# A change to a kernel

A Trainium2 kernel in raw Bass. Each change is traced through the code before it is run; then its result is given, and at the end why.

## The inputs

The reference program's inputs, by name, type and shape:

~~~text
x: float32 [16, 64, 512]
ctx_1024: float32 [16, 1601, 512]
L0_xattn_Wq1: float32 [512, 512]
L0_xattn_Wk1: float32 [512, 512]
L0_xattn_Wv1: float32 [512, 512]
L0_xattn_Wq2: float32 [512, 512]
L0_xattn_Wk2: float32 [512, 512]
L0_xattn_Wv2: float32 [512, 512]
L0_xattn_fc1_w: float32 [512, 512]
L0_xattn_fc1_b: float32 [512]
L0_xattn_fc2_w: float32 [512, 512]
L0_xattn_fc2_b: float32 [512]
L0_xattn_ln1_g: float32 [512]
L0_xattn_ln1_b: float32 [512]
L0_xattn_ln2_g: float32 [512]
L0_xattn_ln2_b: float32 [512]
L0_xattn_ln3_g: float32 [512]
L0_xattn_ln3_b: float32 [512]
L0_attn_W_in: float32 [1536, 512]
L0_attn_conv_w: float32 [768, 4]
L0_attn_conv_b: float32 [768]
L0_attn_W_gates: float32 [1536, 768]
L0_attn_b_gates: float32 [1536]
L0_attn_forget_base: float32 [768]
L0_attn_W_out: float32 [512, 768]
L0_ffn_gate_w: float32 [8, 512]
L0_ffn_gate_proj_w: float32 [8, 1024, 512]
L0_ffn_up_proj_w: float32 [8, 1024, 512]
L0_ffn_down_proj_w: float32 [8, 512, 1024]
~~~

## The kernel

This version passes the check below. Parts that the changes do not touch are left out, as marked.

~~~python
from contextlib import ExitStack
import concourse.bass as bass
from concourse import mybir
from concourse.alu_op_type import AluOpType as ALU
ACT = mybir.ActivationFunctionType
# ... lines 6 to 11 stand in the diff
T = B * S
NT = T // P
DC = D // P
SK = 1601
KT = SK // P
TAIL = SK - KT * P
KB = KT // 4
HID = 768
HC = HID // P
NE, TOPK, FF = 8, 2, 1024
FC = FF // P
CAP = int(1.25 * T / NE)
SLOTS = TOPK * CAP
NS = -(-SLOTS // P)
LAST = SLOTS - (NS - 1) * P
TRASH = NE * SLOTS
# ... lines 28 to 34 stand in the diff
    g += [("t0", i) for i in range(NT)]
    g += [("gt", c, h) for h in range(2) for c in range(DC)]
    g += [("e", h) for h in range(2)]
    g += [("v", i) for i in range(NT)]
    g += [("len", h) for h in range(2)]
    g += [("m2", c) for c in range(DC)]
# ... lines 41 to 57 left out
def perceiver_program(nc, a, out):
    with ExitStack() as ctx:
        def sb(name, shape, dt=F32):
            return ctx.enter_context(nc.sbuf_tensor(name, shape, dt))
        def sem(name):
            return ctx.enter_context(nc.semaphore(name))
        ps = ctx.enter_context(nc.psum_tensor("ps", [P, 8, 512], F32))
        group_at = {name: (g % 8, g // 8) for g, name in enumerate(dense_groups())}
        filled = [sem(f"filled{k}") for k in range(8)]
        evacuated = [sem(f"evacuated{k}") for k in range(8)]
        def bank(*g):
            return ps[:, group_at[g][0], :]
# ... lines 70 to 73 left out
        def wait_filled(eng, *g):
            eng.wait_ge(filled[group_at[g][0]], group_at[g][1] + 1)
        def wait_evacuated(eng, *g):
            eng.wait_ge(evacuated[group_at[g][0]], group_at[g][1] + 1)
        def signals_filled(ins, *g):
# ... lines 79 to 87 stand in the diff
        kidx_self = sb("kidx_self", [P, P])
        sel = sb("sel", [P, P])
        tri = sb("tri", [P, P])
        ones = sb("ones", [P, P])
        lnw = sb("lnw", [P, 7, D])
# ... lines 93 to 106 left out
        convb = sb("convb", [P, HC])
        bgate = sb("bgate", [P, 2 * HC])
        fbase = sb("fbase", [P, HC])
        lac = sb("lac", [P, 8, HC])
# ... lines 111 to 114 left out
        top8 = sb("top8", [P, NT, 8])
        topi = sb("topi", [P, NT, 8], U32)
        oh = sb("oh", [P, NT * TOPK, NE])
        rk = sb("rk", [P, NT * TOPK, NE])
        rt = sb("rt", [P, 8, NT * TOPK])
# ... lines 120 to 127 stand in the diff
                n *= x
            assert off + n <= BIG, (off, shape)
            v = big[:, off:off + n]
# ... lines 131 to 169 stand in the diff
        consts_in, lnw_in, wq1_in, wq2_in, wv1_in = map(sem, ("consts_in", "lnw_in", "wq1_in", "wq2_in", "wv1_in"))
        wv2_in, fc_in, win_in, wga_in, wout_in = map(sem, ("wv2_in", "fc_in", "win_in", "wga_in", "wout_in"))
        zero_set, xs_zeroed, consts_set = sem("zero_set"), sem("xs_zeroed"), sem("consts_set")
        ln_stats, ln_mv, ln_veps, ln_rstd, ln_norm, ln_gain, ln_out = map(
# ... lines 174 to 184 stand in the diff
        rt_shift, rt_exp, rt_step, oh_done, idx_done = map(sem, ("rt_shift", "rt_exp", "rt_step", "oh_done", "idx_done"))
        scattered = sem("scattered")
        wgu_in, wd_in = [sem(f"wgu_in{j}") for j in range(2)], [sem(f"wd_in{j}") for j in range(2)]
        xe_in = [sem(f"xe_in{j}") for j in range(2)]
        xt_done, xt_evac, gu_done, silu_done, hid_done, y_done, y_evac = map(
            sem, ("xt_done", "xt_evac", "gu_done", "silu_done", "hid_done", "y_done", "y_evac"))
        y_out = [sem(f"y_out{j}") for j in range(2)]
        y_all = sem("y_all")
        yg_in = [sem(f"yg_in{j}") for j in range(2)]
        mix_step, out_ready, out_done = map(sem, ("mix_step", "out_ready", "out_done"))
        LAC_STEPS = 2 + 3 + 2 + 2 * (ATANH_TERMS - 2) + 4
        block = ctx.enter_context(nc.Block())
        @block.sync
        def _(sp):
            def load(dst, src, signal):
                sp.dma_start(dst, src).then_inc(signal, 16)
            def weights(dst, src, signal):
                load(dst, src.rearrange("(c p) n -> p c n", p=P), signal)
            x_rows = a["x"].rearrange("(i p) d -> p i d", p=P)
            load(xr[:, 0:2, :], x_rows[:, 0:2, :], x_in[0])
            weights(wq1T, a["wq1T"], wq1_in)
            weights(wk1T, a["wk1T"], wq1_in)
            for j in range(1, 4):
                load(xr[:, 2 * j:2 * j + 2, :], x_rows[:, 2 * j:2 * j + 2, :], x_in[j])
            for t, name in ((ident, "ident"), (own, "own"), (cmask, "cmask"), (kidx_self, "kidx_self"),
                            (sel, "sel"), (tri, "tri"), (ones, "ones"), (convw, "convw"), (fc1b, "fc1b"),
                            (convb, "convb"), (bgate, "bgate"), (fbase, "fbase"), (gwT, "gwT"),
                            (slot_at, "slot_at"), (eidx, "eidx")):
                load(t[:], a[name], consts_in)
            load(kidx[0:S, 0:SK], a["kidx"], consts_in)
            weights(wv1, a["wv1"], wv1_in)
            weights(wq2T, a["wq2T"], wq2_in)
# ... lines 217 to 249 stand in the diff
                weights(wg[j], one, wgu_in[j])
                one = a["w_up"][bass.ds(n, 1), :, :].rearrange("o d f -> (o d) f")
                weights(wu[j], one, wgu_in[j])
            def load_down(n, j):
                one = a["w_down"][bass.ds(n, 1), :, :].rearrange("o f d -> (o f) d")
                weights(wd[j], one, wd_in[j])
            def load_rows(n, j):
                rows = xs[bass.ds(n * SLOTS, SLOTS), :]
                load(xe[j][:, 0:NS - 1, :], rows[0:(NS - 1) * P, :].rearrange("(s p) d -> p s d", p=P), xe_in[j])
                load(xe[j][0:LAST, NS - 1, :], rows[(NS - 1) * P:SLOTS, :], xe_in[j])
            for c in range(HC):
                for h in range(2):
                    wait_filled(sp, "ig", c, h)
# ... lines 263 to 268 stand in the diff
            load_rows(0, 0)
            load_rows(1, 1)
            with sp.Fori(0, NE // 2 - 1) as i:
                for j in range(2):
                    sp.wait_ge(xt_done, NS * (i * 2 + (j + 1)))
                    load_rows(i * 2 + (2 + j), j)
                    sp.wait_ge(gu_done, 2 * FC * (i * 2 + (j + 1)))
                    load_expert(i * 2 + (2 + j), j)
                    sp.wait_ge(y_done, NS * (i * 2 + (j + 1)))
                    load_down(i * 2 + (2 + j), j)
            out_rows = out.rearrange("(i p) d -> p i d", p=P)
            for i in range(NT):
                sp.wait_ge(out_ready, i + 1)
                sp.dma_start(out_rows[:, i, :], xr[:, i, :]).then_inc(out_done, 16)
            sp.wait_ge(out_done, 16 * NT)
        @block.tensor
        def _(pe):
            def product(g, cols, pairs):
                wait_bank_free(pe, *g)
                for k, (lhsT, rhs) in enumerate(pairs):
                    mm = nc.tensor.matmul(bank(*g)[:, 0:cols], lhsT, rhs, start=(k == 0), stop=(k == len(pairs) - 1))
                signals_filled(mm, *g)
            def transpose_rows(g, rows):
                wait_bank_free(pe, *g)
                for c in range(DC):
                    mm = nc.tensor.transpose(bank(*g)[:, c * P:(c + 1) * P], rows[:, c * P:(c + 1) * P], ident[:])
# ... lines 295 to 313 left out
            for h in range(2):
# ... lines 315 to 317 left out
                for q in range(4):
                    for d in range(DC):
                        mm = nc.tensor.matmul(bank("e", h)[:, q * P:(q + 1) * P], gT[:, d, tok(4 * h + q)],
# ... lines 321 to 335 left out
            for i in range(NT):
                wait_evacuated(pe, "pt", i)
                wait_evacuated(pe, "v", i)
                product(("z", i), 512, [(sT[:, i, :], vv[:, i, :])])
# ... lines 340 to 342 left out
            for c in range(DC):
                wait_evacuated(pe, "m2", c)
            for h in range(2):
                for i in range(4 * h, 4 * h + 4):
                    wait_evacuated(pe, "t1", i)
                for c in range(DC):
                    product(("q", c, h), 512, [(m2[:, d, tok(c)], hT[:, d, half(h)]) for d in range(DC)])
# ... lines 350 to 403 stand in the diff
                        mm = nc.tensor.matmul(dst, src, ident[0:S, 0:S], start=True, stop=True)
# ... lines 405 to 436 stand in the diff
                product(("z2", i), 512, [(qT[:, d, tok(i)], wv2[:, d, :]) for d in range(DC)])
            for i in range(NT):
                pe.wait_ge(ln_out, NT + i + 1)
                transpose_rows(("t2", i), hr[:, i, :])
            pe.wait_ge(fc_in, 32)
            for h in range(2):
                for i in range(4 * h, 4 * h + 4):
                    wait_evacuated(pe, "t2", i)
                for c in range(DC):
                    product(("f1", c, h), 512, [(fc1[:, d, tok(c)], hT[:, d, half(h)]) for d in range(DC)])
# ... lines 447 to 461 left out
            pe.wait_ge(wga_in, 16)
            pe.wait_ge(conv_done, HC)
# ... lines 464 to 470 left out
            for i in range(NT):
                pe.wait_ge(gated, HC * (i // 4 + 1))
# ... lines 473 to 477 left out
            for i in range(NT):
                wait_evacuated(pe, "t5", i)
                for d in range(DC):
                    mm = nc.tensor.matmul(bank("lg")[:, i * NE:(i + 1) * NE], hT[:, d, tok(i)], gwT[:, d, :],
# ... lines 482 to 485 left out
            W = TOPK * NE
            for i in range(NT):
                for k in range(i + 1):
                    mm = nc.tensor.matmul(bank("rk")[:, i * W:(i + 1) * W], (tri if k == i else ones)[:],
# ... lines 490 to 494 left out
            def transpose_slots(n, j, s, first=False):
                if s == 0:
                    pe.wait_ge(xe_in[j], n["half"] * 32 + 32)
                if not (first and s == 0):
                    pe.wait_ge(xt_evac, n["n"] * NS + s)
                m = slots(s)
                for d in range(DC):
                    dst, src = ps[:, 7, d * m:(d + 1) * m], xe[j][0:m, s, d * P:(d + 1) * P]
                    if d == 0 and m == LAST:
                        mm = nc.tensor.matmul(dst, src, ident[0:m, 0:m], start=True, stop=True)
                    else:
                        mm = nc.tensor.transpose(dst, src, ident[0:m, 0:m])
                mm.then_inc(xt_done, 1)
            def expert(n, j, nxt, first=False, last=False):
                pe.wait_ge(wgu_in[j], n["half"] * 32 + 32)
                pe.wait_ge(xt_evac, n["n"] * NS + NS)
                for f in range(FC):
                    if not (first and f < 2):
                        pe.wait_ge(hid_done, n["n"] * FC + (f - 1))
                    for w, k in ((wg, 0), (wu, 2)):
                        for d in range(DC):
                            mm = nc.tensor.matmul(ps[:, k + f % 2, 0:SLOTS], w[j][:, d, f * P:(f + 1) * P],
                                                  xeT[j][:, d, :], start=(d == 0), stop=(d == DC - 1))
                        mm.then_inc(gu_done, 1)
# ... lines 519 to 521 left out
                for s in range(NS):
                    if not first:
                        pe.wait_ge(y_evac, n["n"] * NS + (s - NS + 1))
                    for f in range(FC):
                        if s == 0:
                            pe.wait_ge(hid_done, n["n"] * FC + (f + 1))
                        m = slots(s)
                        mm = nc.tensor.matmul(ps[0:m, 4 + s, :], hid[j][:, f, s * P:s * P + m], wd[j][:, f, :],
                                              start=(f == 0), stop=(f == FC - 1))
                    mm.then_inc(y_done, 1)
# ... lines 532 to 542 left out
        def _(act):
# ... lines 544 to 559 left out
            for h in range(2):
                act.wait_ge(sa_shift, h + 1)
                hs = slice(4 * h, 4 * h + 4)
                nc.scalar.activation(sP[:, hs, :], sP[:, hs, :], ACT.Exp, scale=SCALE).then_inc(sa_exp, 1)
            for c in range(2, DC):
                copy_out(m2[:, c, :], bank("m2", c), ("m2", c))
            for i in range(NT):
                copy_out(sT[:, i, :], bank("pt", i)[:, 0:P], ("pt", i))
            for i in range(NT):
                transposed_out("t1", i)
            for h in range(2):
                for c in range(DC):
                    copy_out(qT[:, c, h * 512:(h + 1) * 512], bank("q", c, h), ("q", c, h))
# ... lines 573 to 585 stand in the diff
                                     accum_out=s_cnt[:, j, 6:7]).then_inc(exp_done, 1)
            def step(n, b, jn, jb, first=False, last=False):
# ... lines 588 to 605 stand in the diff
                for c in range(DC):
                    wait_filled(act, "f1", c, h)
                    signals_evacuated(nc.scalar.activation(f1T[:, c, h * 512:(h + 1) * 512], bank("f1", c, h),
                                                           ACT.Relu, bias=fc1b[:, c:c + 1]), "f1", c, h)
            act.wait_ge(lac_step, 2)
# ... lines 611 to 613 left out
            for c in range(HC):
# ... lines 615 to 618 left out
            for c in range(HC):
                for h in range(2):
                    wait_filled(act, "ga", c, h)
# ... lines 622 to 629 left out
            for c in range(HC):
                for h in range(2):
                    wait_evacuated(act, "fg", c, h)
                nc.scalar.activation(alp[:, c, :], alp[:, c, :], ACT.Exp, scale=lac[:, 7, c:c + 1]).then_inc(alpha_done, 1)
            for c in range(HC):
                act.wait_ge(square_done, c + 1)
                nc.scalar.activation(bet[c], bet[c], ACT.Sqrt, bias=consts[:, 1:2], scale=-1.0).then_inc(beta_done, 1)
# ... lines 637 to 648 left out
            def silus(n, first=False):
                for f in range(FC):
                    act.wait_ge(gu_done, n * (2 * FC) + (2 * f + 1))
                    if not (first and f < 2):
                        act.wait_ge(hid_done, n * FC + (f - 1))
                    nc.scalar.activation(sg[f % 2], ps[:, f % 2, 0:SLOTS], ACT.Silu).then_inc(silu_done, 1)
            def slots_out(n, j, s):
                m = P if s < NS - 1 else LAST
                act.wait_ge(xt_done, n * NS + (s + 1))
                nc.scalar.copy(xeT[j][:, :, s * P:s * P + m],
                               ps[:, 7, 0:DC * m].rearrange("p (c m) -> p c m", m=m)).then_inc(xt_evac, 1)
            def expert(n, j, first=False, last=False):
                for f in range(FC):
                    act.wait_ge(gu_done, n * (2 * FC) + (2 * f + 1))
                    if not (first and f < 2):
                        act.wait_ge(hid_done, n * FC + (f - 1))
                    nc.scalar.activation(sg[f % 2], ps[:, f % 2, 0:SLOTS], ACT.Silu).then_inc(silu_done, 1)
# ... lines 666 to 675 left out
        def _(dve):
            V = nc.vector
            def norm_stats(L, i, src):
                n = L * NT + i + 1
                V.bn_stats(stats[:, i, :], src).then_inc(ln_stats, 1)
                dve.wait_ge(ln_stats, n)
                V.bn_aggr(mv[:, i, :], stats[:, i, :]).then_inc(ln_mv, 1)
            def norm_apply(L, i, src):
                dve.wait_ge(ln_rstd, L * NT + i + 1)
                V.tensor_scalar(hr[:, i, :], src, mv[:, i, 0:1], rstd[:, i:i + 1],
                                ALU.subtract, ALU.mult).then_inc(ln_norm, 1)
# ... lines 687 to 704 left out
            for h in range(2):
# ... lines 706 to 709 left out
                V.tensor_reduce(cnt[:, hs[h]], ne[:, hs[h], :], AX_X, ALU.add).then_inc(sa_cnt, 1)
            for h in range(2):
# ... lines 712 to 715 left out
                V.tensor_tensor(onel[:, hs[h]], rlen[:, hs[h]], lens[:, hs[h]], ALU.mult).then_inc(sa_step, 1)
# ... lines 717 to 721 left out
                V.tensor_tensor(sP[:, hs[h], :], sP[:, hs[h], :], bc(mx[:, hs[h]]), ALU.subtract).then_inc(sa_shift, 1)
            for h in range(2):
# ... lines 724 to 726 left out
                chained(V.tensor_tensor(rinv[:, hs[h]], rinv[:, hs[h]], onel[:, hs[h]], ALU.mult))
                V.tensor_tensor(sP[:, hs[h], :], sP[:, hs[h], :], bc(rinv[:, hs[h]]), ALU.mult).then_inc(sa_prob, 1)
            added = [0]
            def residual(name, i, into):
                wait_filled(dve, name, i)
                ins = V.tensor_tensor(into, into, bank(name, i), ALU.add)
                signals_evacuated(ins, name, i)
                wait_evacuated(dve, name, i)
            for i in range(NT):
                residual("z", i, hr[:, i, :])
                norm_stats(1, i, hr[:, i, :])
                if i:
# ... lines 739 to 755 stand in the diff
                                ALU.add, accum_out=s_cnt[0:1, j, 0:1]).then_inc(cnt_done, 1)
# ... lines 757 to 763 stand in the diff
                dve.wait_ge(sm_step, b * 9 + 3)
                V.tensor_tensor(c[:, j, 3:4], c[:, j, 1:2], c[:, j, 2:3], ALU.mult).then_inc(sm_step, 1)
            def shift_max(b, j):
                c = s_cnt
                V.tensor_tensor_reduce(es[j][0:S, :], es[j][0:S, :], kpad[0:S, :], 1.0, -3e38, ALU.add, ALU.max,
                                       c[:, j, 4:5]).then_inc(sm_step, 1)
                dve.wait_ge(sm_step, b * 9 + 5)
                V.tensor_scalar(c[:, j, 5:6], c[:, j, 4:5], -SCALE, None, ALU.mult).then_inc(sm_step, 1)
            def normalise(b, j):
                c = s_cnt
                dve.wait_ge(exp_done, b + 1)
                V.reciprocal(c[:, j, 7:8], c[:, j, 6:7]).then_inc(sm_step, 1)
                dve.wait_ge(sm_step, b * 9 + 7)
                V.tensor_tensor(c[:, j, 7:8], c[:, j, 7:8], c[:, j, 3:4], ALU.mult).then_inc(sm_step, 1)
                dve.wait_ge(sm_step, b * 9 + 8)
                V.tensor_scalar(es[j][0:S, :], es[j][0:S, :], c[:, j, 7:8], None, ALU.mult).then_inc(sm_step, 1)
            def values_out(b, j):
                dve.wait_ge(pt_done, b * 2 + 1)
                V.tensor_copy(pts[:, 0:8, :], ps[:, 6, :].rearrange("p (t q) -> p t q", q=S)).then_inc(pt_evac, 1)
                dve.wait_ge(pt_done, b * 2 + 2)
# ... lines 784 to 814 stand in the diff
                norm_stats(2, i, hr[:, i, :])
                if i:
                    norm_apply(2, i - 1, hr[:, i - 1, :])
            norm_apply(2, NT - 1, hr[:, NT - 1, :])
            lsteps = [0]
# ... lines 820 to 823 left out
            lac_chained(V.tensor_scalar(lac[:, 1, :], fbase[:], -1.0, None, ALU.mult))
# ... lines 825 to 829 left out
            V.tensor_tensor(lac[:, 3, :], lac[:, 2, :], lac[:, 2, :], ALU.mult).then_inc(lac_step, 1)
# ... lines 831 to 837 left out
            V.tensor_scalar(lac[:, 5, :], fbase[:], 0.0, -8.0, ALU.max, ALU.mult).then_inc(lac_step, 1)
# ... lines 839 to 843 left out
            for i in range(NT):
                residual("f2", i, hr[:, i, :])
                V.tensor_tensor(hr[:, i, :], hr[:, i, :], lnw[:, 6, :], ALU.add).then_inc(res_half, 1)
# ... lines 847 to 851 left out
            for i in range(NT):
                dve.wait_ge(ln_out, 2 * NT + i + 1)
                V.tensor_tensor(xr[:, i, :], xr[:, i, :], hr[:, i, :], ALU.add).then_inc(res_sum, 1)
# ... lines 855 to 859 left out
            for c in range(HC):
                src = raw[c % 2].rearrange("p (b s) -> p b s", s=S)
                dst = xhc[:, c, :].rearrange("p (b s) -> p b s", s=S)
                for h in range(2):
                    wait_evacuated(dve, "xh", c, h)
                V.tensor_scalar(xhc[:, c, :], raw[c % 2], convw[:, c, 3:4], convb[:, c:c + 1],
                                ALU.mult, ALU.add).then_inc(conv_step, 1)
# ... lines 867 to 872 left out
            for c in range(HC):
                dve.wait_ge(alpha_done, c + 1)
                V.tensor_tensor(bet[c], alp[:, c, :], alp[:, c, :], ALU.mult).then_inc(square_done, 1)
                dve.wait_ge(square_done, c + 1)
                V.memset(alp[:, c, :].rearrange("p (b s) -> p b s", s=S)[:, :, 0:1], 0.0).then_inc(alpha_reset, 1)
            for h in range(2):
                for c in range(HC):
                    k = h * HC + c
                    cols = slice(h * 512, (h + 1) * 512)
# ... lines 882 to 942 left out
            def expert(n, j, half, first=False):
                for f in range(FC):
                    dve.wait_ge(gu_done, n * (2 * FC) + (2 * f + 2))
                    dve.wait_ge(silu_done, n * FC + (f + 1))
                    V.tensor_tensor(hid[j][:, f, :], sg[f % 2], ps[:, 2 + f % 2, 0:SLOTS], ALU.mult).then_inc(hid_done, 1)
                for s in range(NS):
                    dve.wait_ge(y_done, n * NS + (s + 1))
# ... lines 950 to 952 left out
                    V.tensor_copy(ye[j][0:m, s, :], ps[0:m, 4 + s, :]).then_inc(y_evac, 1)
# ... lines 954 to 958 left out
            for i in range(NT):
                dve.wait_ge(yg_in[i % 2], 32 * (i // 2 + 1))
                for k in range(TOPK):
                    V.scalar_tensor_tensor(xr[:, i, :], yg[i % 2][:, k, :], rt[:, 1, TOPK * i + k:TOPK * i + k + 1],
                                           xr[:, i, :], ALU.mult, ALU.add).then_inc(mix_step if k == 0 else out_ready, 1)
# ... lines 964 to 966 left out
        def _(pool):
            G = nc.gpsimd
            G.memset(consts[:, 0:1], -0.5).then_inc(consts_set, 1)
            G.memset(consts[:, 1:2], 1.0 + 1e-6).then_inc(consts_set, 1)
            G.memset(zeros, 0.0).then_inc(zero_set, 1)
            pool.wait_ge(zero_set, 1)
            pool.dma_start(xs[0:TRASH, :].rearrange("(r p) d -> p r d", p=P),
                           zeros.unsqueeze(1).to_broadcast([P, TRASH // P, D])).then_inc(xs_zeroed, 16)
            pool.wait_ge(consts_set, 2)
            def norm_scale(L, i):
                n = L * NT + i + 1
                pool.wait_ge(ln_mv, n)
                G.tensor_scalar(veps[:, i:i + 1], mv[:, i, 1:2], EPS, None, ALU.add).then_inc(ln_veps, 1)
                pool.wait_ge(ln_veps, n)
                G.tensor_tensor(rstd[:, i:i + 1], veps[:, i:i + 1], consts[:, 0:1], ALU.pow).then_inc(ln_rstd, 1)
            def gain_and_bias(L, i):
                w = 2 * (L - 1)
                pool.wait_ge(ln_norm, L * NT + i + 1)
                G.tensor_tensor(hr[:, i, :], hr[:, i, :], lnw[:, w, :], ALU.mult).then_inc(ln_gain, 1)
                pool.wait_ge(ln_gain, (L - 1) * NT + i + 1)
                G.tensor_tensor(hr[:, i, :], hr[:, i, :], lnw[:, w + 1, :], ALU.add).then_inc(ln_out, 1)
# ... lines 988 to 993 left out
                    gain_and_bias(L, NT - 1)
            norms(0, False)
            pool.wait_ge(lnw_in, 16)
            norms(1, True)
            for h in range(2):
# ... lines 999 to 1013 stand in the diff
            norms(5, False)
            pool.wait_ge(idx_done, 2)
            pool.wait_ge(ln_norm, 6 * NT)
            pool.wait_ge(xs_zeroed, 16)
            for i in range(NT):
                for k in range(TOPK):
                    G.indirect_dma_start(xs, bass.IndirectOffsetOnAxis(scat[:, TOPK * i + k:TOPK * i + k + 1], 0),
                                         hr[:, i, :], None).then_inc(scattered, 16)
            def store(n, j):
                pool.wait_ge(y_evac, n * NS + NS)
                rows = ys[bass.ds(n * SLOTS, SLOTS), :]
                pool.dma_start(rows[0:(NS - 1) * P, :].rearrange("(s p) d -> p s d", p=P),
                               ye[j][:, 0:NS - 1, :]).then_inc(y_out[j], 16)
                pool.dma_start(rows[(NS - 1) * P:SLOTS, :], ye[j][0:LAST, NS - 1, :]).then_inc(y_out[j], 16)
# ... lines 1028 to 1040 left out
def kernel(**inputs):
# ... lines 1042 to 1046 left out
    def cols(w, n):
        return np.ascontiguousarray(w.reshape(n, P).T)
    rows, keys = np.arange(P)[:, None], np.arange(P)[None, :]
# ... lines 1050 to 1052 left out
    kidx = np.concatenate([(np.arange(P)[None, :] * KT + np.arange(KT)[:, None]).reshape(-1), np.arange(KT * P, SK)])
# ... lines 1054 to 1081 left out
~~~

## The check

Each version is built for the chip and then run in the instruction-level simulator with its race detector on. The run must end, and the outputs must be finite and agree with the reference within bounds. A version can fail by a data race, a semaphore race, a deadlock, NaN or inf, wrong values, a read of memory that it has not written, or a refusal by the build. The simulator fills memory that was never written with NaN and refuses most reads of bytes that still belong to an earlier tile.

## Change 1, to the kernel above

~~~diff
--- before.py
+++ after.py
@@ -6,6 +6,7 @@
 AX_X = mybir.AxisListType.X
 F32 = mybir.dt.float32
 U32 = mybir.dt.uint32
+F32R = mybir.dt.float32r
 I16 = mybir.dt.int16
 P = 128
 B, S, D = 16, 64, 512
@@ -28,7 +29,7 @@
 EPS = 1e-5
 SCALE = float((D // 16) ** -0.5)
 NEG = -1e38
-CB = 3
+CB = 2
 ATANH_TERMS = 9
 def dense_groups():
     g = [("m1", c) for c in range(DC)]
@@ -79,9 +80,11 @@
             ins.then_inc(filled[group_at[g][0]], 1)
         def signals_evacuated(ins, *g):
             ins.then_inc(evacuated[group_at[g][0]], 1)
+        BIG = 39016
+        base = -(-nc.sbuf_base // 32) * 32
+        big = sb("big", [P, BIG])
         xr = sb("xr", [P, NT, D])
         hr = sb("hr", [P, NT, D])
-        hT = sb("hT", [P, DC, T])
         ident = sb("ident", [P, P])
         own = sb("own", [P, P])
         cmask = sb("cmask", [P, P])
@@ -120,8 +123,6 @@
         scat = sb("scat", [P, NT * TOPK], U32)
         gath = sb("gath", [P, NT * TOPK], U32)
         s_cnt = sb("s_cnt", [S, CB, 8])
-        BIG = 34920
-        big = sb("big", [P, BIG])
         def at(off, *shape):
             n = 1
             for x in shape:
@@ -131,39 +132,47 @@
             if len(shape) == 2:
                 v = v.rearrange("p (a b) -> p a b", b=shape[1])
             return v
+        def rounded(name, off, *shape):
+            n = 1
+            for x in shape:
+                n *= x
+            assert off + n <= BIG, (off, shape)
+            return nc.alloc_sbuf_tensor_at(name, [P, *shape], F32R, offset=base + 4 * off)
+        HT = 34920
+        hT = at(HT, DC, T)
         wq1T, wk1T, m1 = at(6656, DC, D), at(8704, DC, D), at(10752, DC, D)
-        wq2T, wk2T, gT = at(12800, DC, D), at(14848, DC, D), at(16896, DC, T)
-        wv1, sP, m2, vv = at(20992, DC, D), at(23040, NT, P), at(24064, DC, D), at(26112, NT, D)
-        ne, pad, sT = at(6656, NT, P), at(7680, NT, P), at(16896, NT, P)
-        zeros = at(33316, D)
+        wq2T, wk2T, gT = at(12800, DC, D), at(14848, DC, D), at(27712, DC, T)
+        wv1, sP, m2, vv = at(31808, DC, D), at(33856, NT, P), at(21504, DC, D), at(17408, NT, D)
+        ne, pad, sT = at(6656, NT, P), at(7680, NT, P), at(8704, NT, P)
+        zeros = at(24300, D)
         CW = (KT + 1) * D
         cbuf = [at(j * CW, KT + 1, D) for j in range(CB)]
-        cT = [hT[:, :, 0:512], hT[:, :, 512:1024]]
-        qT = at(19968, DC, T)
-        es = [at(24064 + j * SK, SK) for j in range(CB)]
-        pts = at(28867, KT + 1, S)
-        qs = [at(29699 + j * 256, DC, S) for j in range(CB)]
-        kidx, wv2, kpad = at(30467, 801).bitcast(I16), at(31268, DC, D), at(33316, SK)
-        fc1, fc2, f1T = at(6656, DC, D), at(8704, DC, D), at(24064, DC, T)
-        wga, win, alp = at(0, HC, 2 * HID), at(13312, DC, 2 * HID), at(13312, HC, T)
-        xhc, gel = at(19456, HC, T), at(25600, HC, T)
-        bet = [at(9216 + c * T, T) if c < 4 else at(31744 + (c - 4) * T, T) for c in range(HC)]
-        wout = hT[:].rearrange("p c t -> p (c t)")[:, 0:HC * D].rearrange("p (c d) -> p c d", d=D)
+        qT = at(13312, DC, T)
+        es = [at(17408 + j * (SK + 1), SK) for j in range(CB)]
+        pts = at(20612, KT + 1, S)
+        qs = [rounded(f"qs{j}", 21448 + j * DC * P, DC, P) for j in range(CB)]
+        qf = [at(31808 + j * 256, DC, S) for j in range(CB)]
+        osb = at(22472, D)
+        kpad, kidx, wv2 = at(23240, SK), at(24848, 801).bitcast(I16), at(25656, DC, D)
+        cT = [[rounded(f"cT{j}{part}", (HT, 27712)[j] + part * DC * 512, DC, 512) for part in range(2)]
+              for j in range(2)]
+        fc1, fc2, f1T = at(0, DC, D), at(2048, DC, D), at(17408, DC, T)
+        wout, wga, win, alp = at(0, HC, D), at(4096, HC, 2 * HID), at(27712, DC, 2 * HID), at(27712, HC, T)
+        xhc, gel = at(13312, HC, T), at(19456, HC, T)
+        bet = [at(o, T) for o in (25600, 26624, 33856, HT, HT + 1024, HT + 2048)]
         hflat = hr[:].rearrange("p i d -> p (i d)")
         raw = [hflat[:, j * T:(j + 1) * T] for j in range(2)]
         sgi = [hflat[:, 2 * T + j * 512:2 * T + (j + 1) * 512] for j in range(2)]
         EW = 2 * DC * FF + FC * D
-        wg = [at(j * EW, DC, FF) for j in range(2)]
-        wu = [at(j * EW + DC * FF, DC, FF) for j in range(2)]
-        wd = [at(j * EW + 2 * DC * FF, FC, D) for j in range(2)]
-        hid = [at(2 * EW + j * FC * SLOTS, FC, SLOTS) for j in range(2)]
-        ye = [at(29696 + j * NS * D, NS, D) for j in range(2)]
+        wg = [at(3072 + j * EW, DC, FF) for j in range(2)]
+        wu = [at(3072 + j * EW + DC * FF, DC, FF) for j in range(2)]
+        wd = [at(3072 + j * EW + 2 * DC * FF, FC, D) for j in range(2)]
+        hid = [at(27648 + j * FC * SLOTS, FC, SLOTS) for j in range(2)]
+        ye = [at(j * NS * D, NS, D) for j in range(2)]
         yg = [at(32768 + j * 2 * D, TOPK, D) for j in range(2)]
         xe = [hflat[:, j * NS * D:(j + 1) * NS * D].rearrange("p (s d) -> p s d", d=D) for j in range(2)]
-        htf = hT[:].rearrange("p c t -> p (c t)")
-        xeT = [htf[:, j * DC * SLOTS:(j + 1) * DC * SLOTS].rearrange("p (c s) -> p c s", s=SLOTS)
-               for j in range(2)]
-        sg = [htf[:, 2560 + j * SLOTS:2560 + (j + 1) * SLOTS] for j in range(2)]
+        xeT = [at(HT + j * DC * SLOTS, DC, SLOTS) for j in range(2)]
+        sg = [at(HT + 2560 + j * SLOTS, SLOTS) for j in range(2)]
         xs = nc.dram_tensor("xs", (TRASH + TOPK * T, D), F32, kind="Internal").ap()
         ys = nc.dram_tensor("ys", (TRASH, D), F32, kind="Internal").ap()
         x_in = [sem(f"x_in{j}") for j in range(4)]
@@ -174,11 +183,12 @@
             sem, ("ln_stats", "ln_mv", "ln_veps", "ln_rstd", "ln_norm", "ln_gain", "ln_out"))
         res_sum, res_half = sem("res_sum"), sem("res_half")
         sa_step, sa_cnt, sa_shift, sa_exp, sa_prob = map(sem, ("sa_step", "sa_cnt", "sa_shift", "sa_exp", "sa_prob"))
-        ctx_in = [sem(f"ctx_in{j}") for j in range(CB)]
-        q_ready, tp_done, tp_act, tp_dve, e_done, e_evac = map(
-            sem, ("q_ready", "tp_done", "tp_act", "tp_dve", "e_done", "e_evac"))
+        ctx_in = [[sem(f"ctx_in{j}_{kb}") for kb in range(KB + 1)] for j in range(CB)]
+        q_high, q_ready, tp_done, tp_high, tp_low, e_done, e_high, e_evac = map(
+            sem, ("q_high", "q_ready", "tp_done", "tp_high", "tp_low", "e_done", "e_high", "e_evac"))
         cnt_ne, cnt_done, len_done, sm_step, exp_done = map(sem, ("cnt_ne", "cnt_done", "len_done", "sm_step", "exp_done"))
-        pt_done, pt_evac, o_done, o_evac = map(sem, ("pt_done", "pt_evac", "o_done", "o_evac"))
+        pt_done, pt_evac, pv_done, o_copied, o_done, o_evac = map(
+            sem, ("pt_done", "pt_evac", "pv_done", "o_copied", "o_done", "o_evac"))
         conv_step, conv_done, lac_step, lac_done = map(sem, ("conv_step", "conv_done", "lac_step", "lac_done"))
         alpha_done, square_done, alpha_reset, beta_done = map(sem, ("alpha_done", "square_done", "alpha_reset", "beta_done"))
         rec_step, gated = sem("rec_step"), sem("gated")
@@ -217,33 +227,34 @@
             weights(wk2T, a["wk2T"], wq2_in)
             load(lnw[:], a["lnw"].partition_broadcast(P), lnw_in)
             weights(wv2, a["wv2"], wv2_in)
-            def load_context(n, j):
+            def load_context(n, j, kb):
                 rows = a["ctx"][bass.ds(n, 1), :, :].rearrange("o k d -> (o k) d")
-                load(cbuf[j][:, 0:KT, :], rows[0:KT * P, :].rearrange("(p k) d -> p k d", k=KT), ctx_in[j])
-                load(cbuf[j][0:TAIL, KT, :], rows[KT * P:SK, :], ctx_in[j])
-            load_context(0, 0)
+                if kb == KB:
+                    load(cbuf[j][0:TAIL, KT, :], rows[KT * P:SK, :], ctx_in[j][kb])
+                else:
+                    load(cbuf[j][:, 4 * kb:4 * kb + 4, :],
+                         rows[0:KT * P, :].rearrange("(p k) d -> p k d", k=KT)[:, 4 * kb:4 * kb + 4, :], ctx_in[j][kb])
+            for kb in range(KB + 1):
+                load_context(0, 0, kb)
             for h in range(2):
                 for c in range(DC):
                     wait_evacuated(sp, "q", c, h)
-            load_context(1, 1)
-            load_context(2, 2)
-            with sp.Fori(0, 4) as i:
+            for kb in range(KB + 1):
+                load_context(1, 1, kb)
+            with sp.Fori(0, B // CB - 1) as i:
                 for j in range(CB):
-                    sp.wait_ge(o_done, i * CB + (j + 1))
-                    load_context(i * CB + (CB + j), j)
-            sp.wait_ge(o_done, 13)
-            load_context(15, 0)
-            sp.wait_ge(o_done, 14)
+                    for kb in range(KB + 1):
+                        sp.wait_ge(pv_done, i * (CB * (KB + 1)) + (j * (KB + 1) + kb + 1))
+                        load_context(i * CB + (CB + j), j, kb)
+            sp.wait_ge(pv_done, (B - 1) * (KB + 1))
             weights(fc1, a["fc1_w"], fc_in)
             weights(fc2, a["fc2_w"], fc_in)
-            sp.wait_ge(o_done, 15)
+            sp.wait_ge(e_done, B * (KB + 1))
             weights(win, a["w_inT"], win_in)
+            sp.wait_ge(pv_done, B * (KB + 1))
+            weights(wga, a["w_gatesT"], wga_in)
             for i in range(NT):
                 wait_filled(sp, "f2", i)
-            weights(wga, a["w_gatesT"], wga_in)
-            for c in range(HC):
-                for h in range(2):
-                    wait_filled(sp, "ga", c, h)
             weights(wout, a["w_outT"], wout_in)
             def load_expert(n, j):
                 one = a["w_gate"][bass.ds(n, 1), :, :].rearrange("o d f -> (o d) f")
@@ -263,6 +274,8 @@
             load_expert(0, 0)
             sp.wait_ge(gated, 2 * HC)
             load_down(0, 0)
+            for i in range(NT):
+                wait_filled(sp, "wo", i)
             load_expert(1, 1)
             load_down(1, 1)
             sp.wait_ge(scattered, 16 * NT * TOPK)
@@ -350,54 +363,46 @@
             for h in range(2):
                 for c in range(DC):
                     wait_evacuated(pe, "q", c, h)
-            def transpose_block(n, j, kb, first=False):
-                if kb == 0:
-                    pe.wait_ge(ctx_in[j], n["ctx"])
+            def transpose_block(n, landed, j, kb, first=False):
+                pe.wait_ge(ctx_in[j][kb], landed)
                 if kb == KB:
-                    pe.wait_ge(tp_act, n["n"] * 6 + 5)
+                    pe.wait_ge(tp_low, n * 13 + 9)
                     for d in range(DC):
                         mm = nc.tensor.transpose(ps[:, 0, d * TAIL:(d + 1) * TAIL],
                                                  cbuf[j][0:TAIL, KT, d * P:(d + 1) * P], ident[0:TAIL, 0:TAIL])
                     mm.then_inc(tp_done, 1)
                     return
                 for d in range(DC):
-                    if d < 2 and not (first and kb == 0):
-                        pe.wait_ge(tp_act, n["n"] * 6 + (2 * kb - 1 + d))
-                        if d == 0 and kb == 0:
-                            pe.wait_ge(tp_dve, n["n"] * 7)
-                    if d >= 2 and not (first and kb == 0):
-                        pe.wait_ge(tp_dve, n["n"] * 7 + (2 * kb - 1 + d - 2 - (1 if kb == 0 else 0)))
+                    if kb:
+                        pe.wait_ge(tp_low, n * 13 + (4 * kb - 3 + d))
+                    elif d == 0 and not first:
+                        pe.wait_ge(tp_low, n * 13)
                     for t in range(4):
                         mm = nc.tensor.transpose(ps[:, d, t * P:(t + 1) * P],
                                                  cbuf[j][:, 4 * kb + t, d * P:(d + 1) * P], ident[:])
                     mm.then_inc(tp_done, 1)
             def scores(n, j, kb, first=False):
                 if kb == 0:
-                    pe.wait_ge(q_ready, n["n"] + 1)
-                if kb == KB:
-                    pe.wait_ge(tp_dve, n["n"] * 7 + 7)
-                else:
-                    pe.wait_ge(tp_act, n["n"] * 6 + (2 * kb + 2))
-                    pe.wait_ge(tp_dve, n["n"] * 7 + (2 * kb + 2))
+                    pe.wait_ge(q_ready, n + 1)
+                pe.wait_ge(tp_low, n * 13 + min(4 * kb + 4, 13))
                 if not (first and kb < 2):
-                    pe.wait_ge(e_evac, n["n"] * 4 + (kb - 1))
-                w = TAIL if kb == KB else 512
+                    pe.wait_ge(e_evac, n * 4 + (kb - 1))
+                w = TAIL + 1 if kb == KB else 512
                 for d in range(DC):
-                    mm = nc.tensor.matmul(ps[0:S, 4 + kb % 2, 0:w], qs[j][:, d, :], cT[kb % 2][:, d, 0:w],
-                                          start=(d == 0), stop=(d == DC - 1))
+                    for part in range(2):
+                        mm = nc.tensor.matmul(ps[:, 4 + kb % 2, 0:w], qs[j][:, d, :], cT[kb % 2][part][:, d, 0:w],
+                                              start=(d == 0 and part == 0), stop=(d == DC - 1 and part == 1))
                 mm.then_inc(e_done, 1)
-            def spread_length(n, j, first=False):
-                pe.wait_ge(cnt_done, n["n"] + 1)
-                if not first:
-                    pe.wait_ge(o_evac, n["n"])
-                nc.tensor.matmul(ps[0:S, 7, 256:257], ones[0:1, 0:S], s_cnt[0:1, j, 0:1],
+            def spread_length(n, j):
+                pe.wait_ge(cnt_done, n + 1)
+                nc.tensor.matmul(ps[0:S, 6, 256:257], ones[0:1, 0:S], s_cnt[0:1, j, 0:1],
                                  start=True, stop=True).then_inc(len_done, 1)
             def values(b, j):
-                pe.wait_ge(sm_step, b["n"] * 9 + 9)
+                pe.wait_ge(sm_step, b * 9 + 9)
                 for t in range(KT + 1):
                     if t == 8:
                         mm.then_inc(pt_done, 1)
-                        pe.wait_ge(pt_evac, b["n"] * 3 + 1)
+                        pe.wait_ge(pt_evac, b * 3 + 1)
                     m = P if t < KT else TAIL
                     dst, src = ps[0:m, 6, (t % 8) * S:(t % 8 + 1) * S], es[j][0:S, t * P:t * P + m]
                     if t % 8 == 0:
@@ -405,32 +410,42 @@
                     else:
                         mm = nc.tensor.transpose(dst, src, ident[0:S, 0:S])
                 mm.then_inc(pt_done, 1)
-                pe.wait_ge(pt_evac, b["n"] * 3 + 3)
+                for t in range(KT + 1):
+                    if t == 8:
+                        pe.wait_ge(pt_evac, b * 3 + 3)
+                    m = P if t < KT else TAIL
+                    mm = nc.tensor.matmul(ps[0:S, 7, :], pts[0:m, t, :], cbuf[j][0:m, t, :],
+                                          start=(t == 0), stop=(t == KT))
+                    if t % 4 == 3 or t == KT:
+                        mm.then_inc(pv_done, 1)
+            def transpose_output(b):
+                pe.wait_ge(o_copied, b + 1)
                 for d in range(DC):
-                    for t in range(KT + 1):
-                        m = P if t < KT else TAIL
-                        mm = nc.tensor.matmul(ps[:, 7, d * S:(d + 1) * S], cbuf[j][0:m, t, d * P:(d + 1) * P],
-                                              pts[0:m, t, :], start=(t == 0), stop=(t == KT))
+                    dst, src = ps[:, 6, d * S:(d + 1) * S], osb[0:S, d * P:(d + 1) * P]
+                    if d == 0:
+                        mm = nc.tensor.matmul(dst, src, ident[0:S, 0:S], start=True, stop=True)
+                    else:
+                        mm = nc.tensor.transpose(dst, src, ident[0:S, 0:S])
                 mm.then_inc(o_done, 1)
-            def step(n, b, jn, jb, first=False, last=False):
+            def step(n, landed, b, jn, jb, first=False, last=False):
                 if not last:
-                    transpose_block(n, jn, 0, first)
+                    transpose_block(n, landed, jn, 0, first)
                     for kb in range(1, KB + 1):
-                        transpose_block(n, jn, kb, first)
+                        transpose_block(n, landed, jn, kb, first)
                         scores(n, jn, kb - 1, first)
                     scores(n, jn, KB, first)
                 if not first:
                     values(b, jb)
                 if not last:
-                    spread_length(n, jn, first)
-            def count(n, ctx):
-                return {"n": n, "ctx": ctx}
-            step(count(0, 32), None, 0, None, first=True)
-            with pe.Fori(0, (B - 1) // CB) as i:
-                for j in range(CB):
-                    jn = (j + 1) % CB
-                    step(count(i * CB + (j + 1), i * 32 + (64 if jn == 0 else 32)), count(i * CB + j, None), jn, j)
-            step(None, count(B - 1, None), None, 0, last=True)
+                    spread_length(n, jn)
+                if not first:
+                    transpose_output(b)
+            step(0, 16, None, 0, None, first=True)
+            with pe.Fori(0, B // CB - 1) as i:
+                step(i * CB + 1, i * 16 + 16, i * CB, 1, 0)
+                step(i * CB + 2, i * 16 + 32, i * CB + 1, 0, 1)
+            step(B - 1, 16 * (B // CB), B - 2, 1, 0)
+            step(None, None, B - 1, None, 1, last=True)
             pe.wait_ge(wv2_in, 16)
             pe.wait_ge(o_evac, B)
             for i in range(NT):
@@ -573,13 +588,18 @@
             def block_out(n, kb, first=False):
                 if not (first and kb < 2):
                     act.wait_ge(e_done, n * 4 + (kb - 1))
-                for d in range(2):
+                if kb == KB:
+                    act.wait_ge(tp_done, n * 13 + 13)
+                    nc.scalar.copy(cT[kb % 2][0][:, :, 0:TAIL],
+                                   ps[:, 0, 0:DC * TAIL].rearrange("p (c t) -> p c t", t=TAIL)).then_inc(tp_high, 1)
+                    return
+                for d in range(DC):
                     act.wait_ge(tp_done, n * 13 + (4 * kb + d + 1))
-                    nc.scalar.copy(cT[kb % 2][:, d, :], ps[:, d, :]).then_inc(tp_act, 1)
-            def scores_out(n, j, kb):
+                    nc.scalar.copy(cT[kb % 2][0][:, d, :], ps[:, d, :]).then_inc(tp_high, 1)
+            def scores_high(n, j, kb):
                 act.wait_ge(e_done, n * 4 + (kb + 1))
                 w = TAIL if kb == KB else 512
-                nc.scalar.copy(es[j][0:S, kb * 512:kb * 512 + w], ps[0:S, 4 + kb % 2, 0:w]).then_inc(e_evac, 1)
+                nc.scalar.copy(es[j][0:S, kb * 512:kb * 512 + w], ps[S:P, 4 + kb % 2, 0:w]).then_inc(e_high, 1)
             def probabilities(b, j):
                 act.wait_ge(sm_step, b * 9 + 6)
                 nc.scalar.activation(es[j][0:S, :], es[j][0:S, :], ACT.Exp, bias=s_cnt[:, j, 5:6], scale=SCALE,
@@ -588,18 +608,24 @@
                 if not last:
                     block_out(n, 0, first)
                     block_out(n, 1, first)
-                    scores_out(n, jn, 0)
+                    scores_high(n, jn, 0)
                 if not first:
                     probabilities(b, jb)
                 if not last:
                     block_out(n, 2)
-                    for kb in range(1, KB + 1):
-                        scores_out(n, jn, kb)
+                    scores_high(n, jn, 1)
+                    block_out(n, KB)
+                    scores_high(n, jn, 2)
+                    scores_high(n, jn, 3)
+                if not first:
+                    act.wait_ge(pv_done, b * (KB + 1) + (KB + 1))
+                    nc.scalar.copy(osb[0:S, :], ps[0:S, 7, :]).then_inc(o_copied, 1)
             step(0, None, 0, None, first=True)
-            with act.Fori(0, (B - 1) // CB) as i:
-                for j in range(CB):
-                    step(i * CB + (j + 1), i * CB + j, (j + 1) % CB, j)
-            step(None, B - 1, None, 0, last=True)
+            with act.Fori(0, B // CB - 1) as i:
+                step(i * CB + 1, i * CB, 1, 0)
+                step(i * CB + 2, i * CB + 1, 0, 1)
+            step(B - 1, B - 2, 1, 0)
+            step(None, B - 1, None, 1, last=True)
             for i in range(NT):
                 transposed_out("t2", i)
             for h in range(2):
@@ -739,17 +765,23 @@
                     norm_apply(1, i - 1, hr[:, i - 1, :])
             norm_apply(1, NT - 1, hr[:, NT - 1, :])
             dve.wait_ge(xs_zeroed, 16)
-            def block_out(n, kb, first=False):
-                if not (first and kb < 2):
-                    dve.wait_ge(e_done, n * 4 + (kb - 1))
+            def block_out(n, kb):
                 if kb == KB:
-                    dve.wait_ge(tp_done, n * 13 + 13)
-                    V.tensor_copy(cT[kb % 2][:, :, 0:TAIL],
-                                  ps[:, 0, 0:DC * TAIL].rearrange("p (c t) -> p c t", t=TAIL)).then_inc(tp_dve, 1)
+                    dve.wait_ge(tp_high, n * 13 + 13)
+                    V.tensor_tensor(cT[kb % 2][1][:, :, 0:TAIL],
+                                    ps[:, 0, 0:DC * TAIL].rearrange("p (c t) -> p c t", t=TAIL),
+                                    cT[kb % 2][0][:, :, 0:TAIL].bitcast(F32), ALU.subtract).then_inc(tp_low, 1)
                     return
-                for d in range(2, DC):
-                    dve.wait_ge(tp_done, n * 13 + (4 * kb + d + 1))
-                    V.tensor_copy(cT[kb % 2][:, d, :], ps[:, d, :]).then_inc(tp_dve, 1)
+                for d in range(DC):
+                    dve.wait_ge(tp_high, n * 13 + (4 * kb + d + 1))
+                    V.tensor_tensor(cT[kb % 2][1][:, d, :], ps[:, d, :], cT[kb % 2][0][:, d, :].bitcast(F32),
+                                    ALU.subtract).then_inc(tp_low, 1)
+            def scores_out(n, j, kb):
+                dve.wait_ge(e_high, n * 4 + (kb + 1))
+                w = TAIL if kb == KB else 512
+                cols = slice(kb * 512, kb * 512 + w)
+                V.tensor_tensor(es[j][0:S, cols], es[j][0:S, cols], ps[0:S, 4 + kb % 2, 0:w], ALU.add)\
+                    .then_inc(e_evac, 1)
             def count_keys(n, j):
                 dve.wait_ge(e_evac, n * 4 + 4)
                 V.tensor_scalar(kpad[0:1, :], es[j][0:1, :], 0.0, None, ALU.not_equal,
@@ -757,7 +789,7 @@
             def shift(b, j):
                 c = s_cnt
                 dve.wait_ge(len_done, b + 1)
-                V.tensor_copy(c[:, j, 1:2], ps[0:S, 7, 256:257]).then_inc(sm_step, 1)
+                V.tensor_copy(c[:, j, 1:2], ps[0:S, 6, 256:257]).then_inc(sm_step, 1)
                 dve.wait_ge(sm_step, b * 9 + 1)
                 V.reciprocal(c[:, j, 2:3], c[:, j, 1:2]).then_inc(sm_step, 1)
                 V.tensor_scalar(kpad[0:S, :], kidx[0:S, 0:SK], c[:, j, 1:2], NEG, ALU.is_ge, ALU.mult).then_inc(sm_step, 1)
@@ -784,31 +816,41 @@
                 V.tensor_copy(pts[:, 8:KT, :], ps[:, 6, 0:(KT - 8) * S].rearrange("p (t q) -> p t q", q=S))\
                     .then_inc(pt_evac, 1)
                 V.tensor_copy(pts[0:TAIL, KT, :], ps[0:TAIL, 6, (KT - 8) * S:(KT - 7) * S]).then_inc(pt_evac, 1)
+            def output_out(b):
                 dve.wait_ge(o_done, b + 1)
                 V.tensor_copy(qT[:, :, bass.ds(b * S, S)],
-                              ps[:, 7, 0:DC * S].rearrange("p (c q) -> p c q", q=S)).then_inc(o_evac, 1)
+                              ps[:, 6, 0:DC * S].rearrange("p (c q) -> p c q", q=S)).then_inc(o_evac, 1)
             def step(n, b, jn, jb, first=False, last=False):
                 if not last:
-                    block_out(n, 0, first)
+                    block_out(n, 0)
                 if not first:
                     shift(b, jb)
                 if not last:
-                    block_out(n, 1, first)
+                    block_out(n, 1)
+                    scores_out(n, jn, 0)
                 if not first:
                     shift_max(b, jb)
                 if not last:
                     block_out(n, 2)
+                    scores_out(n, jn, 1)
                     block_out(n, KB)
+                    scores_out(n, jn, 2)
                 if not first:
                     normalise(b, jb)
+                if not last:
+                    scores_out(n, jn, 3)
+                if not first:
                     values_out(b, jb)
                 if not last:
                     count_keys(n, jn)
+                if not first:
+                    output_out(b)
             step(0, None, 0, None, first=True)
-            with dve.Fori(0, (B - 1) // CB) as i:
-                for j in range(CB):
-                    step(i * CB + (j + 1), i * CB + j, (j + 1) % CB, j)
-            step(None, B - 1, None, 0, last=True)
+            with dve.Fori(0, B // CB - 1) as i:
+                step(i * CB + 1, i * CB, 1, 0)
+                step(i * CB + 2, i * CB + 1, 0, 1)
+            step(B - 1, B - 2, 1, 0)
+            step(None, B - 1, None, 1, last=True)
             dve.wait_ge(lnw_in, 16)
             for i in range(NT):
                 residual("z2", i, hr[:, i, :])
@@ -999,15 +1041,18 @@
                 for c in range(DC):
                     wait_evacuated(pool, "q", c, h)
             def queries(n, j):
-                G.tensor_copy(qs[j], qT[:, :, bass.ds(n * S, S)]).then_inc(q_ready, 1)
+                G.tensor_copy(qf[j], qT[:, :, bass.ds(n * S, S)]).then_inc(q_high, 1)
+                pool.wait_ge(q_high, n * 2 + 1)
+                G.tensor_tensor(qs[j][:, :, 0:S], qf[j], ones[:, 0:S].unsqueeze(1).to_broadcast([P, DC, S]),
+                                ALU.mult).then_inc(q_high, 1)
+                pool.wait_ge(q_high, n * 2 + 2)
+                G.tensor_tensor(qs[j][:, :, S:P], qf[j], qs[j][:, :, 0:S].bitcast(F32), ALU.subtract).then_inc(q_ready, 1)
             for j in range(CB):
                 queries(j, j)
-            with pool.Fori(0, (B - 1) // CB - 1) as i:
+            with pool.Fori(0, B // CB - 1) as i:
                 for j in range(CB):
                     pool.wait_ge(e_done, i * (4 * CB) + (4 * j + 4))
                     queries(i * CB + (CB + j), j)
-            pool.wait_ge(e_done, 4 * (B - CB))
-            queries(B - 1, 0)
             norms(2, True)
             norms(3, True)
             norms(4, False)
~~~

### Trace

1. Hunks in order.
- Adds `F32R`; `CB` goes from 3 to 2.
- `BIG` becomes 39016, `big` is allocated first, and `hT` moves inside it at 34920. A `rounded` helper makes F32R tensors at `base + 4 * off`.
- Many `at(...)` offsets are remapped. `cT` gets high and low parts, `qs` is 128 wide, and `qf` and `osb` are new.
- `ctx_in` becomes one semaphore per (j, kb). New: `q_high`, `tp_high`/`tp_low`, `e_high`, `pv_done`, `o_copied`.
- sync: context loaded per block; new waits before `fc1`, `win`, `wga`, `wout` and expert 1.
- tensor: banks 0-3 wait on `tp_low`; scores use F32R over 128 rows; values go through bank 7 and a transpose in bank 6; the length is in bank 6.
- scalar: copies high parts, `scores_high`, `osb`.
- vector: low parts, `scores_out`, `output_out`.
- gpsimd: splits the queries into halves.

2. Space. Old 34920 plus `hT` 4·1024 = 4096 gives 39016, exactly the new `BIG`. `s_cnt` shrinks, and rounding `base` costs under 32 bytes. Offsets 21448, 21960, 27712, 29760, 34920 and 36968 times 4 are all multiples of 32, so the two views line up if `big` starts at `base`. How `nc.alloc_sbuf_tensor_at` books overlapping space is not printed.

3. Map during cross attention, in fp32 columns: cbuf 0-6656 and 6656-13312; qT 13312-17408; es 17408-19009 and 19010-20611; pts 20612-21444; qs 21448-22472; osb 22472-22984; kpad 23240-24841; kidx 24848-25649; wv2 25656-27704; cT[1] 27712-31808; qf 31808-32320; cT[0] 34920-39016. These are all disjoint. Does `zeros` at 24300-24812 collide? Only with kpad, and the vector engine has `dve.wait_ge(xs_zeroed, 16)` first. The early loads of kidx and wv2 touch neither zeros, m2 (21504-23552) nor vv (17408-21504).

4. Do new writes hit live self-attention data? cT[0] covers hT and cT[1] covers gT. Tensor waits for all "q" groups evacuated before the first transpose, so readers of hT, m2 and gT have finished before scalar writes. Pool and sync wait for the same groups before qs, qf and cbuf[1]. These aliases close.

5. Context counts. `landed` runs 16 for n=0; i=0 gives 16 (n=1, j=1) and 32 (n=2, j=0); i=6 gives 112 for n=13 and 128 for n=14; the last, n=15, takes 16·8 = 128. Slot j=0 holds 0,2,…,14, eight loads; n=14 is the eighth, 128. Sync reloads block kb after `i * 8 + j * 4 + kb + 1`; `pv_done` rises at t=3, 7, 11, 12, four per batch, matching blocks 0-3. Only one load per semaphore is in flight, which the Trainium skill's DMA page asks for. The loop's largest batch is 6·2+3 = 15.

6. Banks 0-3. Block kb, d waits `tp_low` ≥ 13n + 4kb−3+d: for kb=1, d=0 that is 13n+1, block 0's d=0. The tail waits 13n+9, block 2's d=0, the last user of bank 0. The next batch waits 13n. Vector waits `tp_high` before reading the same bank, so scalar and vector do not meet there. Does vector lack an `e_done` wait before overwriting cT low? Scalar waits `e_done` 4n+kb−1 before raising `tp_high`; that is scores kb−2, the last reader of that cT slot. It closes through scalar.

7. Scores. TAIL = 1601−1536 = 65, so `w = TAIL + 1` reads column 65 of cT[1], which the tail does not write. Is it NaN? Block 1 wrote all 512 columns of both parts of cT[1] earlier in the same batch. Output column 65 is finite and never read. Rows 0-63 hold the high query and rows 64-127 the remainder; `scores_high` copies `ps[S:P]` into es and vector adds `ps[0:S]` after `e_high`. The sum is the complete split product. The PSUM add has one PSUM operand, as the Vector engine allows. Zero context rows still give exact zero for the count.

8. Progress. Tensor runs T0 T1 S0 T2 S1 T3 S2 S3, values(b), length(n), output(b). Scalar runs blocks 0 and 1, high 0, exp(b), block 2, high 1, tail, high 2, high 3, osb(b). Vector's shift(b) needs `len_done` from the previous step; exp(b) needs `sm_step` 9b+6 from shift_max, which needs only so0 before it; T3 needs `tp_low` 13n+9, before so1; S3 needs `e_evac` 4n+2, so1. normalise(b) precedes so3, and no tensor wait in scores needs so3. values needs 9b+9; count_keys precedes the tensor's length wait; output_out waits for `o_done` last. No cycle.

9. Banks 6 and 7. The `o_evac` wait left `spread_length`. Can bank 6 be written while read? The length comes after values, whose pv waits `pt_evac` 3b+3, so vector's reads are over. transpose_output writes columns 0-255 and leaves the length at 256, since `start` clears bits and not data; vector reads it only after `o_done`. The next values waits `sm_step` 9(b+1)+9, raised after output_out on the same vector queue; the Trainium skill's PSUM page gives that queue as strict FIFO. Bank 7 is rewritten only after `transpose_output` waited `o_copied`. osb is overwritten after the next `pv_done`, which tensor issues after its transpose reads. PE matmuls complete in order.

10. Buffers with CB=2. es[j] for n is first written after S0(n), which tensor issues after values(n−2). qs[j] is rewritten after `e_done` 8i+4j+4, batch 2i+j's last score. `q_high` is 2n+1 and 2n+2, two per call, and the Pool waits separate its chained reads. Pool newly reads `ones`: loaded under `consts_in`, whose waits are in left-out lines, but the awaited "q" evacuations follow tensor's use of ident from that same group.

11. Later weights. fc1/fc2 at 0-4096 follow `pv_done` 60, when cbuf[0]'s batch 14 is done. win 27712-33856 follows `e_done` 64, freeing cT[1] and qf. wga 4096-13312 follows 64 and stops at qT. wout 0-3072 follows all f2. bet[3..5] lie on hT, first shown written after all "fg" evacuations; t5 follows the wo loop, which waits `gated` 12.

12. Experts. wg/wu[0] take 3072-11264, only old wga, after the "ig" waits. wd[0] 11264-15360 overlaps xhc after `gated`; the earlier layout overwrote xhc at that same point with expert 1, while gel stayed untouched, so wo reading gel fits. Expert 1 at 15360-27648 now covers gel, and the added "wo" wait guards it. hid ends at 32768, yg at 34816, ye at 3072, sg at 38120.

13. The riskiest access is bank 6 shared by length, probabilities and output; it closes by vector order ahead of `sm_step` 9b+9. Remaining doubt lies in overlapping F32R allocations and left-out readers of xhc, gel and bet. No fault was found, so a pass is expected.

Verdict before the run: it passes the check (chance of passing: 76 in 100).

### Result

The version passed the check.

## Why change 1 passed

A near version was refused by the build:

~~~text
AssertionError: ran out of SBUF while allocating tensor rt (dt.float32[128, 8, 16]); need 512B, have 448B (base=228896, top=229344)
  line 1124, in kernel: perceiver_program(nc, a, out)
  line 122, in perceiver_program: rt = sb("rt", [P, 8, NT * TOPK])
  line 62, in sb: return ctx.enter_context(nc.sbuf_tensor(name, shape, dt))
~~~

From that version to this one:

~~~diff
--- before.py
+++ after.py
@@ -81,5 +81,5 @@
         def signals_evacuated(ins, *g):
             ins.then_inc(evacuated[group_at[g][0]], 1)
-        BIG = 39528
+        BIG = 39016
         base = -(-nc.sbuf_base // 32) * 32
         big = sb("big", [P, BIG])
@@ -152,5 +152,5 @@
         pts = at(20612, KT + 1, S)
         qs = [rounded(f"qs{j}", 21448 + j * DC * P, DC, P) for j in range(CB)]
-        qf = [at(39016 + j * 256, DC, S) for j in range(CB)]
+        qf = [at(31808 + j * 256, DC, S) for j in range(CB)]
         osb = at(22472, D)
         kpad, kidx, wv2 = at(23240, SK), at(24848, 801).bitcast(I16), at(25656, DC, D)
~~~

It could most easily have broken at SBUF space. `BIG = 39016` equals the old 34920 plus the 4096 columns of the moved `hT`, so `big` grows only by what the separate `hT` gives up.

The near version had `BIG = 39528`: 512 more fp32 columns, 2048 bytes per partition, for a `qf` of its own at 39016. Its message says `rt` needs 512B and has 448B. With 2048 bytes back, `rt` fits. After it stand `scat`, `gath` and `s_cnt`, 64 bytes each; if nothing is padded, 2496 - 512 - 192 leaves 1792 bytes. The rule comes from the message: allocation must stay below top=229344. The SBUF page's figure of about 208 KiB usable is lower because it leaves out the 16 KiB of DMA scratch.

The saving makes `qf` share columns 31808 to 32320, first with `wv1`, later with `win`. Pool waits for every "q" group evacuated before `queries`, after the self-attention that used `wv1`. For `win`, `sp.wait_ge(e_done, B * (KB + 1))` waits for count 64; each batch's scores wait for `q_ready`, raised by the last Pool read of `qf`. The race detector passed this sharing.

On a chip. No chip run of this version is shown, and a pass in the simulator leaves that open.

The trace in hindsight. Step 2 decided the space question: its sum 34920 + 4096 = 39016 is right, though it formed no byte slack. Steps 3, 4 and 11 close the shared `qf` columns.

Step 8 has one false claim: "no tensor wait in scores needs so3". Scores kb=1 of the next batch wait `e_evac` at 4(n+1), which is the so3 of batch n. That wait falls one step later, so no cycle follows.

Step 12 is wrong that 3072 to 11264 is "only old wga": `wga` starts at 4096, and columns 3072 to 4096 last held the end of `fc2` (2048 to 4096). No fault follows, since sync has waited for every "f2" group filled before it loads `wout` and then expert 0.

Step 13 called bank 6 the riskiest access, while the near run broke on space. Its doubt about overlapping F32R allocations is settled for the build and simulator. Steps 10, 11 and 12 rested partly on left-out lines, for `ones`, `t5` and the readers of `gel`.

To carry over. When separate SBUF tensors move into one large hand-mapped buffer, add its bytes to everything allocated after it, and for each column range reused to save space find the wait that ends the previous use and the one that guards the next.
